# A change to a kernel

A Trainium2 kernel in raw Bass. Each change is traced through the code before it is run; then its result is given, and at the end why.

## The inputs

From the reference program:

~~~python
kernel_name = 'mk_recurrent_d2_jaxref_r8_9f4800'
~~~

The reference program's inputs, by name, type and shape:

~~~text
L0_attn_in_features: float32 [4, 1024, 128]
L0_attn_W_q: float32 [128, 128]
L0_attn_W_k: float32 [128, 128]
L0_attn_W_v: float32 [128, 128]
L0_attn_W_o: float32 [128, 128]
L0_ffn_W1: float32 [512, 128]
L0_ffn_b1: float32 [512]
L0_ffn_W2: float32 [128, 512]
L0_ffn_b2: float32 [128]
L0_ffn_scale: float32 []
L1_attn_Wq: float32 [128, 128]
L1_attn_Wk: float32 [128, 128]
L1_attn_Wv: float32 [128, 128]
L1_attn_Wg: float32 [128, 128]
L1_ffn_router_w: float32 [8, 128]
L1_ffn_router_b: float32 [8]
L1_ffn_fc1_w: float32 [8, 512, 128]
L1_ffn_fc1_b: float32 [8, 512]
L1_ffn_fc2_w: float32 [8, 128, 512]
L1_ffn_fc2_b: float32 [8, 128]
L1_ffn_layer_scale: float32 [8, 128]
~~~

## The kernel

This version passes the check below. Parts that the changes do not touch are left out, as marked.

~~~python
from contextlib import ExitStack
import numpy as np
import concourse.bass as bass
from concourse import mybir
F32 = mybir.dt.float32
BF16 = mybir.dt.bfloat16
I32 = mybir.dt.int32
ALU = mybir.AluOpType
ACT = mybir.ActivationFunctionType
AX = mybir.AxisListType
P = 128
B, S, D = 4, 1024, 128
# ... lines 13 to 15 left out
HALF = 512
FF = 512
FC = FF // P
# ... lines 19 to 49 left out
class Space:
# ... lines 51 to 57 left out
    def sb(self, name, shape, dt=F32):
        return self.stack.enter_context(self.nc.sbuf_tensor(name, shape, dt))
    def psum(self, name):
        return self.stack.enter_context(self.nc.psum_tensor(name, [P, 8, HALF], F32))
    def sem(self, name):
        return self.stack.enter_context(self.nc.semaphore(name))
def slot_width(slot):
    c, jt = slot
    return HALF * (c + 1) - max(HALF * c, P * jt)
def max_width(t, c):
    return min(HALF, P * (t + 1) - HALF * c)
def packs(w):
# ... lines 70 to 76 stand in the diff
            score(i)
        for part in range(2):
            for _, _, causal in both:
                if causal:
                    causal(i, part)
class Groups:
    def __init__(self, m):
# ... lines 84 to 89 left out
        self.max_done, self.max_read = m.sem("max_doneB"), m.sem("max_readB")
# ... lines 91 to 93 left out
    def fill_maximum(self, nc, s, unit, bank, done):
        heads, t, c = unit
        w, (choose, hide, _) = max_width(t, c), self.masks
        rows = lambda hq: slice(ROWS * (hq % 2), ROWS * (hq % 2) + ROWS)
        def score(i):
            r, a, to = rows(heads[i]), heads[i] // 2, w * i
            ins = nc.tensor.matmul(bank[:, to:to + w], self.q[r, s, a, t * P:t * P + P],
                                   self.k[r, s, a, HALF * c:HALF * c + w], start=True, stop=(c < t // 4))
            if c < t // 4:
                ins.then_inc(done, 1)
        def causal(i, part):
            r, to = rows(heads[i]), w * (i + 1)
            ins = nc.tensor.matmul(bank[:, to - P + ROWS * part:to], choose[r, part, :], hide[r, part, ROWS * part:P],
                                   start=False, stop=(part == 1))
            if part == 1 and i == len(heads) - 1:
                ins.then_inc(done, 1)
        return len(heads), score, None if c < t // 4 else causal
    def read_maximum(self, nc, par, unit, bank):
        heads, t, c = unit
        w = max_width(t, c)
        table, col = (self.mx, t) if c == 0 else (self.mx2, t - 4)
        if len(heads) == 1:
            dst, src = table[:, par, heads[0] % 2, heads[0] // 2, col:col + 1], bank[:, 0:w]
        else:
            dst, src = table[:, par, heads[0] % 2, :, col], bank[:, 0:2 * w].rearrange("p (a w) -> p a w", w=w)
        return nc.vector.tensor_reduce(dst, src, AX.X, ALU.max)
# ... lines 120 to 122 left out
        for half in range(2):
# ... lines 124 to 127 left out
        for half in range(2):
# ... lines 129 to 133 left out
class SecondLayer:
    def __init__(self, m, kept_until):
# ... lines 136 to 143 left out
        self.headT, self.last_out = m.sb("headTC", [P, S]), m.sb("last_outC", [P, HALF])
        self.stat, self.mom, self.held = m.sb("statC", [P, NT, 6]), m.sb("momC", [P, NT, 2]), m.sb("heldC", [P, 1])
        self.var, self.rstd = m.sb("varC", [P, NT]), m.sb("rstdC", [P, NT])
        self.xnT = m.sb("xnTC", [P, 2, S])
        self.x1, self.xn = m.sb("x1C", [P, NT, D]), m.sb("xnC", [P, NT, D])
        names = ("const init den_loaded rden_ready rden_stored in_loaded heads_loaded gated head_ready s_done x1_half x1_ready stats "
                 "moments var_ready rstd_ready xn_ready turned xnT_ready").split()
# ... lines 151 to 162 left out
def store_heads(sp, A, x, c, held, stored):
    b, s = divmod(x, QUADS)
    for hq in range(4):
        sp.dma_start(A["o0"][b, 4 * s + hq, :, c * HALF:(c + 1) * HALF], held[VW * hq:VW * hq + 2 * DH, :]).then_inc(stored[c], 16)
# ... lines 167 to 214 left out
        self.causal, self.before, self.rank = m.sb("causalD", [P, P]), m.sb("beforeR", [P, P], BF16), m.sb("rankR", [P, NE])
# ... lines 216 to 219 left out
class ExpertBuffers:
    def __init__(self, m):
        self.ident = m.sb("identE", [P, P])
        self.x = m.sb("xE", [P, BUFS, SLOT_TILES, ROW])
        self.fc1, self.fc2 = m.sb("fc1E", [P, BUFS, FF]), m.sb("fc2E", [P, BUFS, FC, D])
        self.b1, self.b2, self.ls = m.sb("b1E", [P, BUFS, FC]), m.sb("b2E", [P, BUFS, D]), m.sb("lsE", [P, BUFS, D])
# ... lines 226 to 245 left out
def project_and_ffn(nc, A, groups, kept_until):
    LOW, HIGH = slice(0, P // 2), slice(P // 2, P)
    with Space(nc) as m:
        ps = m.psum("psA")
# ... lines 250 to 252 left out
        w1, w2 = m.sb("w1A", [P, FF]), m.sb("w2A", [P, FC, P])
        b1, b2 = m.sb("b1A", [P, FC]), m.sb("b2A", [P, D])
        scale = m.sb("scaleA", [P, 1])
        first = m.sb("firstA", [P, 8 * D])
        eps, power = m.sb("epsA", [P, NT]), m.sb("powA", [P, NT])
        warm = m.sb("warmA", [P, NT])
        x = m.sb("xA", [P, NT, D])
        stat, mom, held = m.sb("statA", [P, NT, 6]), m.sb("momA", [P, NT, 2]), m.sb("heldA", [P, 1])
        var, rstd, shift = m.sb("varA", [P, NT]), m.sb("rstdA", [P, NT]), m.sb("shiftA", [P, NT])
        xn, xnT = m.sb("xnA", [P, NT, D]), m.sb("xnTA", [P, 2, S])
# ... lines 263 to 269 stand in the diff
        vaug = m.sb("vaugA", [P, 2, NT, H, VC])
        u = m.sb("uA", [P, 2, NT, D])
        loaded, ready = m.sem("constA"), m.sem("initA")
        x_loaded, stats, moments = m.sem("x_loadedA"), m.sem("statsA"), m.sem("momentsA")
        var_ready, rstd_ready, shift_ready, xn_ready = (m.sem(n) for n in ("var_readyA", "rstd_readyA", "shift_readyA", "xn_readyA"))
        turned, xnT_ready = m.sem("turnedA"), m.sem("xnT_readyA")
        projected, v_done, v_kept = m.sem("projectedA"), m.sem("v_doneA"), m.sem("v_keptA")
        first_moved, odd_ready, w_ready = m.sem("first_movedA"), m.sem("odd_readyA"), m.sem("w_readyA")
        terms_ready, roped_ready = m.sem("terms_readyA"), m.sem("roped_readyA")
        hi_ready, rest_ready = m.sem("hi_readyA"), m.sem("rest_readyA")
        mid_ready, lo_ready = m.sem("mid_readyA"), m.sem("lo_readyA")
# ... lines 281 to 287 stand in the diff
        fours = [slice(4 * half, 4 * half + 4) for half in range(2)]
        with nc.Block() as block:
            @block.sync
            def _(sp):
                def load(b):
                    sp.dma_start(x[:, :, :], A["x"][b].rearrange("(t p) c -> p t c", p=P)).then_inc(x_loaded, 16)
                def store_parts(b, name, part):
# ... lines 295 to 339 left out
            def _(dve):
# ... lines 341 to 349 left out
                def rope(b, half):
                    dve.wait_ge(roped_ready, 2 * b + half + 1)
                    dve.wait_ge(projected, 2 * b + half + 1)
                    for j in range(2):
                        V.tensor_tensor(terms[:, half, 2 * j, :], ps[:, 4 + j, :], cos[:, halves[half]], ALU.mult)
                        for source, target in ((LOW, HIGH), (HIGH, LOW)):
                            ins = V.tensor_tensor(terms[target, half, 2 * j + 1, :], ps[source, 4 + j, :], sin[source, halves[half]],
                                                  ALU.mult)
                    ins.then_inc(terms_ready, 1)
                def weights(b):
# ... lines 360 to 374 stand in the diff
                    if half == 0 and b >= 2:
                        dve.wait_ge(stored[b % 2], 16 * STORES * (b // 2))
# ... lines 377 to 382 stand in the diff
                    V.memset(aug[:, i, :], float(i)).then_inc(ready, 1)
                statistics(0)
                groups.clear(V, groups.q)
                groups.clear(V, groups.k)
                dve.wait_ge(loaded, 16 * (len(consts) + 2))
                for b in range(B):
                    if b:
                        add_bias(b - 1, 0)
# ... lines 391 to 409 stand in the diff
                pool.sem_inc(roped_ready, 2)
                def deviation(b):
                    pool.wait_ge(moments, NT * (b + 1))
                    nc.gpsimd.tensor_scalar(shift[:, :], mom[:, :, 0], -1.0, None, ALU.mult).then_inc(shift_ready, 1)
                    nc.gpsimd.tensor_tensor(var[:, :], mom[:, :, 1], eps[:, :], ALU.add).then_inc(var_ready, 1)
                    pool.wait_ge(var_ready, b + 1)
                    nc.gpsimd.tensor_tensor(rstd[:, :], var[:, :], power[:, :], ALU.pow).then_inc(rstd_ready, 1)
# ... lines 417 to 419 left out
                def rope(b, half):
                    pool.wait_ge(terms_ready, 2 * b + half + 1)
                    for j in range(2):
                        ins = nc.gpsimd.tensor_tensor(roped[:, j, halves[half]], terms[:, half, 2 * j, :],
                                                      terms[:, half, 2 * j + 1, :], ALU.add)
                    ins.then_inc(roped_ready, 1)
                def remainder(b, half):
                    pool.wait_ge(hi_ready, 2 * b + half + 1)
                    for j in range(2):
                        ins = nc.gpsimd.tensor_tensor(rest[:, j, halves[half]], roped[:, j, halves[half]],
                                                      hi[:, b % 2, j, halves[half]], ALU.subtract)
                    ins.then_inc(rest_ready, 1)
                def last_part(b, half):
                    pool.wait_ge(mid_ready, 2 * b + half + 1)
                    for j in range(2):
                        ins = nc.gpsimd.tensor_tensor(lo[:, b % 2, j, halves[half]], rest[:, j, halves[half]],
                                                      mid[:, b % 2, j, halves[half]], ALU.subtract)
# ... lines 437 to 450 left out
            def _(act):
# ... lines 452 to 464 left out
                def columns(b):
                    for half in range(2):
                        act.wait_ge(turned, 2 * b + half + 1)
                        nc.scalar.copy(xnT[:, b % 2, halves[half]], ps[:, 4 + half, :]).then_inc(xnT_ready, 1)
# ... lines 469 to 475 left out
                def first_part(b, half):
                    act.wait_ge(roped_ready, 2 * b + half + 3)
                    nc.scalar.copy(hi[:, b % 2, :, halves[half]], roped[:, :, halves[half]]).then_inc(hi_ready, 1)
                def second_part(b, half):
                    act.wait_ge(rest_ready, 2 * b + half + 1)
                    nc.scalar.copy(mid[:, b % 2, :, halves[half]], rest[:, :, halves[half]]).then_inc(mid_ready, 1)
                def gelu(b, half):
                    for c in range(FC):
                        act.wait_ge(h_done, 2 * FC * b + FC * half + c + 1)
                        if half == 1 and c == 0:
                            act.wait_ge(u_done, 2 * b + 1)
# ... lines 487 to 512 left out
            @block.tensor
            def _(pe):
                def turn_rows(b):
                    for t in range(NT):
                        pe.wait_ge(xn_ready, NT * b + t + 1)
                        ins = nc.tensor.transpose(ps[:, 4 + t // 4, (t % 4) * P:(t % 4) * P + P], xn[:, t, :], ident[:, :])
                        if t % 4 == 3:
                            ins.then_inc(turned, 1)
                def project(b, half):
                    for j in range(2):
                        ins = nc.tensor.matmul(ps[:, 4 + j, :], w_proj[:, j, :], xnT[:, b % 2, halves[half]], start=True, stop=True)
                    ins.then_inc(projected, 1)
                def values(b):
                    for t in range(NT):
                        ins = nc.tensor.matmul(ps[:, 6 + t // 4, (t % 4) * P:(t % 4) * P + P], xnT[:, b % 2, t * P:t * P + P],
                                               w_proj[:, 2, :], start=True, stop=True)
                        if t % 4 == 3:
                            ins.then_inc(v_done, 1)
                def two_maxima(n):
# ... lines 532 to 568 stand in the diff
                    feed_forward(b, 0)
# ... lines 570 to 580 stand in the diff
def attention(nc, A, groups, second, kept_until):
    NQ = B * QUADS
    slots = [(0, 0), (0, 1), (0, 3), (0, 2), (1, 0), (1, 2), (1, 4), (1, 5), (1, 3), (1, 7), (1, 6), (1, 1)]
    units = MAX_UNITS
    steps = [(j, heads) for j, slot in enumerate(slots) for heads in packs(slot_width(slot))]
    assert [max_width(t, c) for _, t, c in units[16:] + units[:16]] == [slot_width(slots[j]) for j, _ in steps]
    UNITS, SLOTS_B = len(units), len(slots)
# ... lines 588 to 593 left out
        first = [(x + 2, g) for g in range(AHEAD)]
        after = [(x + 1, g) for g in range(AHEAD, UNITS)] + first[:DELAY] + [(x + 1, None)] + first[DELAY:]
# ... lines 596 to 599 left out
    assert order[:EARLY] == [(0, g) for g in range(EARLY)]
# ... lines 601 to 610 left out
    with Space(nc) as m:
        ps = m.psum("psB")
# ... lines 613 to 622 left out
        out = [m.sb("outB", [P, HALF]), second.last_out]
        v = m.sb("vB", [P, QUADS, NT * 4 * VC + VW - VC])
        probs = m.sb("probsB", [P, DEEP, HALF])
# ... lines 626 to 628 left out
        max_done, max_read, combined, split = groups.max_done, groups.max_read, m.sem("combinedB"), m.sem("splitB")
# ... lines 630 to 632 left out
        halves = [slice(HALF * i, HALF * i + HALF) for i in range(2)]
        fours = [slice(4 * i, 4 * i + 4) for i in range(2)]
        half = [slice(ROWS * i, ROWS * i + ROWS) for i in range(2)]
        with nc.Block() as block:
            @block.sync
            def _(sp):
                def load_values(x):
                    b, s = divmod(x, QUADS)
                    sp.dma_start(v[:, s, 0:NT * 4 * VC].rearrange("p (t f) -> p t f", t=NT), A["v0"][b].rearrange(
                        "p (t f) -> p t f", t=NT)[:, :, s * 4 * VC:(s + 1) * 4 * VC]).then_inc(in_loaded[s], 16)
# ... lines 643 to 661 left out
                for x in range(GROUPS_AHEAD + 1):
                    load_values(x)
                sp.wait_ge(max_read, place_of[0, None] + 1)
                place(0)
                for x in range(GROUPS_AHEAD + 1, QUADS):
                    groups.load_first(sp, A, 0, x)
                    load_values(x)
                for x in range(NQ):
# ... lines 670 to 676 left out
                    if x + 1 < NQ:
                        sp.wait_ge(max_read, place_of[x + 1, None] + 1)
# ... lines 679 to 699 left out
                    if x + QUADS < NQ:
                        sp.wait_ge(pv_done, SLOTS_B * (x + 1))
                        groups.load_first(sp, A, *divmod(x + QUADS, QUADS))
                        load_values(x + QUADS)
            @block.vector
            def _(dve):
# ... lines 706 to 708 left out
                for n, (x, g) in list(enumerate(order))[EARLY:]:
                    if n == EARLY + AHEAD:
# ... lines 711 to 716 left out
                    dve.wait_ge(max_done, n + 1)
                    if g is None:
                        if x >= 2:
                            dve.wait_ge(neg_placed[par], PLACED * (x // 2))
                        nc.vector.tensor_copy(neg[:, par, :], mxb[n % RING][0:64, 0:P]).then_inc(max_read, 1)
                        continue
                    groups.read_maximum(nc, par, units[g], mxb[n % RING]).then_inc(max_read, 1)
                    if g == UNITS - 1:
                        dve.wait_ge(max_read, n + 1)
# ... lines 726 to 729 left out
                for half_of in halves:
# ... lines 731 to 740 left out
                for part, t4 in enumerate(fours):
                    dve.wait_ge(g2["x1_half"], part + 1)
                    nc.vector.tensor_tensor(x1[:, t4, :], x1[:, t4, :], second.x[:, t4, :], ALU.add).then_inc(g2["x1_ready"], 1)
# ... lines 744 to 756 left out
            def _(pool):
# ... lines 758 to 785 left out
                nc.gpsimd.tensor_tensor(second.var[:, :], second.mom[:, :, 1], second.eps[:, :], ALU.add).then_inc(g2["var_ready"], 1)
# ... lines 787 to 789 left out
            def _(act):
# ... lines 791 to 799 left out
                for x in range(NQ):
                    for e, (j, heads) in enumerate(steps):
# ... lines 802 to 812 left out
                        if x == NQ - 1 and e == TURN_AT + 2:
                            for part, half_of in enumerate(halves):
                                act.wait_ge(g2["turned"], part + 1)
                                nc.scalar.copy(second.xnT[:, 0, half_of], ps[:, part, :]).then_inc(g2["xnT_ready"], 1)
                keep(NQ - 1, 1)
            @block.tensor
            def _(pe):
                def turn_over(x):
                    n = place_of[x, None]
                    pe.wait_ge(max_read, n - RING + 1)
                    pe.wait_ge(split, 4 * (x + 1))
                    pe.wait_ge(loaded, 16 + 1)
                    nc.tensor.transpose(mxb[n % RING][0:64, 0:P], parts[:, x % 2, :, :].rearrange("p a r -> p (a r)"),
                                        ident[:, :]).then_inc(max_done, 1)
                def for_maximum(x, g):
                    n = place_of[x, g]
                    s = x % QUADS
                    if n >= RING:
                        pe.wait_ge(max_read, n - RING + 1)
                    if g == 0 and x >= GROUPS_AHEAD:
                        pe.wait_ge(in_loaded[s], LOADS * (x // QUADS + 1))
                    return groups.fill_maximum(nc, s, units[g], mxb[n % RING], max_done)
                def for_products(x, e):
# ... lines 836 to 838 left out
                    i0 = max(HALF * c, P * jt)
# ... lines 840 to 843 left out
                    elif n >= WIDER:
                        pe.wait_ge(max_read, len(order))
# ... lines 846 to 861 left out
                def products(x, j):
# ... lines 863 to 870 left out
                    for hq in range(4):
                        at, heads = next((e, heads) for e, (jj, heads) in enumerate(steps) if jj == j and hq in heads)
                        to = offset(heads, hq, w)
                        ins = nc.tensor.matmul(pv[VW * hq:VW * hq + VW, HALF - w:HALF], v[:, s, VC * (4 * jt + hq):VC * (4 * jt + hq) + VW],
# ... lines 875 to 880 left out
                def output_projection():
                    pe.wait_ge(g2["const"], 16 * 7)
                    pe.wait_ge(max_read, len(order))
# ... lines 884 to 897 left out
                for x, g in prologue[EARLY:]:
                    if g is None:
                        turn_over(x)
                    else:
                        side_by_side(for_maximum(x, g))
                waiting = []
                for x in range(NQ):
                    todo = stream(x)
                    pe.wait_ge(neg_placed[x % 2], PLACED * (x // 2 + 1))
                    for e, (j, heads) in enumerate(steps):
# ... lines 908 to 912 left out
                        side_by_side(*both)
# ... lines 914 to 924 left out
def between_layers(nc, A, groups, L, second, order, kept_until, last_parts):
    with Space(nc) as m:
        ps = m.psum("psC")
# ... lines 928 to 931 left out
        stat, mom, held, var, rstd, xn, xnT = (second.stat, second.mom, second.held, second.var, second.rstd, second.xn, second.xnT)
# ... lines 933 to 936 left out
        terms = m.sb("termsC", [P, 2, 4, HALF])
# ... lines 938 to 947 left out
        halves = [slice(half * HALF, half * HALF + HALF) for half in range(2)]
# ... lines 949 to 951 left out
        with nc.Block() as block:
            @block.sync
            def _(sp):
# ... lines 955 to 964 left out
                def pair(it, last):
                    x1_out = [[as_held(A[n][bass.ds(it * 2 + i + 1, 1)]) for n in ("x1", "xn1")]
                              for i in range(1 if last else 2)]
                    here = [bass.ds(it * 2 + i, 1) for i in range(2)]
                    vd, gd = [as_held(A["v1"][at]) for at in here], [as_held(A["g1"][at]) for at in here]
# ... lines 970 to 979 left out
                    if last:
# ... lines 981 to 988 left out
                    for i in range(2):
# ... lines 990 to 992 left out
                        if not last:
# ... lines 994 to 996 left out
                        if not last or i == 0:
# ... lines 998 to 1006 left out
                        if not last or i == 0:
# ... lines 1008 to 1017 left out
            def _(dve):
# ... lines 1019 to 1023 left out
                def heads(at):
                    dve.wait_ge(g["heads_loaded"], at(LOADS, LOADS))
                    for half, c in enumerate(halves):
                        nc.vector.tensor_tensor(headT[:, c], oT[:, c], scale[:, c], ALU.mult).then_inc(g["head_ready"], 1)
                def residual(at):
# ... lines 1029 to 1035 left out
                    for half, t4 in enumerate(fours):
                        dve.wait_ge(g["x1_half"], at(2, half + 1))
                        nc.vector.tensor_tensor(x1[:, t4, :], x1[:, t4, :], x[:, t4, :], ALU.add).then_inc(g["x1_ready"], 1)
# ... lines 1039 to 1047 left out
                    nc.vector.tensor_scalar(var[:, :], mom[:, :, 1], LN_EPS, None, ALU.add).then_inc(g["var_ready"], 1)
                    nc.vector.tensor_scalar(shift[:, :], mom[:, :, 0], -1.0, None, ALU.mult).then_inc(g["shift_ready"], 1)
                def pair(it, last):
                    for i in range(2):
                        at, ahead = turn(it, i), turn(it, i + 1)
                        def rope(half):
                            dve.wait_ge(g["roped_ready"], at(2, half + 1))
                            dve.wait_ge(g["projected"], at(2, half + 1))
                            for j in range(4):
                                ins = nc.vector.tensor_tensor(terms[:, half, j, :], ps[:, 2 + j, :], tables[:, j, halves[half]],
# ... lines 1058 to 1070 left out
                        nc.vector.tensor_tensor(L[:, NT * b:NT * b + NT, :], ps[:, 0, 0:NT * NE].rearrange("p (t e) -> p t e", e=NE),
                                                b_router[:, None, :].broadcast_to((P, NT, NE)),
                                                ALU.add).then_inc(g["logits_ready"], 1)
# ... lines 1074 to 1083 left out
            def _(pool):
# ... lines 1085 to 1093 left out
                def pair(it, last):
                    for i in range(2):
                        at = turn(it, i)
                        def rope(half):
# ... lines 1098 to 1100 left out
                            for j, ready in ((1, "k_roped"), (0, "roped_ready")):
                                nc.gpsimd.tensor_tensor(roped[:, j, halves[half]], terms[:, half, 2 * j, :],
                                                        terms[:, half, 2 * j + 1, :], ALU.add).then_inc(g[ready], 1)
                        rope(0)
                        if not last or i == 0:
                            deviation(turn(it, i + 1))
                        rope(1)
                        for half, c in enumerate(halves):
# ... lines 1109 to 1112 left out
                        for half, c in enumerate(halves if not last or i == 0 else ()):
# ... lines 1114 to 1121 left out
            def _(act):
# ... lines 1123 to 1125 left out
                def columns(at, i, half):
                    act.wait_ge(g["turned"], at(2, half + 1))
                    nc.scalar.copy(xnT[:, i, halves[half]], ps[:, half, :]).then_inc(g["xnT_ready"], 1)
                def pair(it, last):
                    for i in range(2):
                        at, ahead = turn(it, i), turn(it, i + 1)
                        def first_part(half):
                            act.wait_ge(g["roped_ready"], at(2, half + 3))
                            nc.scalar.copy(hi[i][:, :, halves[half]], roped[:, :, halves[half]]).then_inc(g["hi_ready"], 1)
                        def second_part(half):
                            act.wait_ge(g["rest_ready"], at(2, half + 1))
                            nc.scalar.copy(mid[i][:, :, halves[half]], rest[:, :, halves[half]]).then_inc(g["mid_ready"], 1)
                        if not last or i == 0:
# ... lines 1139 to 1151 left out
                        if not last or i == 0:
# ... lines 1153 to 1160 left out
                        for half in range(2 if not last or i == 0 else 0):
# ... lines 1162 to 1165 left out
                        for half in range(2):
                            act.wait_ge(g["inter_done"], at(2, half + 1))
                            nc.scalar.copy(inter[:, i, halves[half]], ps[:, 4 + half, :]).then_inc(g["inter_kept"], 1)
# ... lines 1169 to 1172 left out
            def _(pe):
# ... lines 1174 to 1188 left out
                def project(b, half):
                    for j in range(4):
                        if b and half == 0 and j >= 2:
                            pe.wait_ge(g["inter_kept"], 2 * b + j - 2)
                        ins = nc.tensor.matmul(ps[:, 2 + j, :], w_proj[:, j, :], xnT[:, b % 2, halves[half]], start=True, stop=True)
                    ins.then_inc(g["projected"], 1)
# ... lines 1195 to 1203 left out
                def by_token(b, j):
                    for t in range(NT):
                        if j == 1 and t % 4 == 0:
                            pe.wait_ge(g["v_kept"], 2 * b + t // 4 + 1)
                        ins = nc.tensor.matmul(place(6, t), xnT[:, b % 2, t * P:t * P + P], w_vg[:, j, :], start=True, stop=True)
                        if t % 4 == 3:
                            ins.then_inc(g["vg_done"], 1)
                pe.wait_ge(g["xnT_ready"], 2)
                project(0, 0)
                for b in range(B):
                    it, i = divmod(b, 2)
                    ahead = turn(it, i + 1)
                    pe.wait_ge(g["xnT_ready"], 2 * b + 2)
# ... lines 1217 to 1221 left out
                    project(b, 1)
# ... lines 1223 to 1225 left out
                    for t in range(NT):
                        ins = nc.tensor.matmul(ps[:, 0, t * NE:t * NE + NE], xnT[:, i, t * P:t * P + P], w_router[:, :],
# ... lines 1228 to 1253 left out
                    if b + 1 < B:
                        pe.wait_ge(g["xnT_ready"], 2 * b + 4)
                        project(b + 1, 0)
def routing(nc, A, m, counts, L, order):
    TK = 2 * NTILES
    before, rank, loaded = order.before, order.rank, order.loaded
# ... lines 1260 to 1266 left out
    first = m.sb("firstR", [P, 2, NTILES])
    chosen = m.sb("chosenR", [P, 2, NTILES, NE])
    both, winv = m.sb("bothR", [P, NTILES]), m.sb("winvR", [P, NTILES])
# ... lines 1270 to 1287 left out
    def count_tokens(pe, banks, filled):
# ... lines 1289 to 1291 left out
        nc.tensor.matmul(banks[:, 0:HALF], before[:, :], rhs, start=True, stop=True)
        nc.tensor.matmul(banks[:, HALF:2 * HALF], ones_b[:, :], rhs, start=True, stop=True).then_inc(filled, 1)
    def choose(dve, counts_read, counts_at):
        V = nc.vector
# ... lines 1296 to 1316 left out
        link(V.tensor_reduce(total[:, :], e[:, :, :], AX.X, ALU.add))
# ... lines 1318 to 1325 left out
        for kk in range(2):
# ... lines 1327 to 1341 left out
            if kk == 0:
                ready()
                link(V.scalar_tensor_tensor(p[1][:, :, :], chosen[:, 0], -2.0, p[0][:, :, :], ALU.mult, ALU.add))
                yield
        ready()
        link(V.tensor_tensor(both[:, :], best[:, 0, :], best[:, 1, :], ALU.add))
        yield
        ready()
        link(V.tensor_scalar(both[:, :], both[:, :], TOP_EPS, None, ALU.add))
# ... lines 1351 to 1370 left out
        for x in range(NE):
            ins = V.tensor_tensor_scan(upto[:, :, x], ones[:, :], tile_n[:, :, x], 0.0, ALU.mult, ALU.add)
# ... lines 1373 to 1379 left out
        link(V.tensor_tensor(pos[:, :, :], pos[:, :, :], inside, ALU.add))
# ... lines 1381 to 1385 left out
        link(V.tensor_reduce(own[:, :], pos[:, :, :], AX.X, ALU.add))
# ... lines 1387 to 1392 left out
        link(V.scalar_tensor_tensor(slot[:, :], flat2[1], -float(SLOTS), own[:, :], ALU.mult, ALU.add))
        yield
        ready()
        link(V.tensor_scalar(slot[:, :], slot[:, :], float(NE * SLOTS - NO_SLOT), None, ALU.add))
# ... lines 1397 to 1401 left out
        V.tensor_scalar(flat2[4], slot[:, :], float(NO_SLOT), None, ALU.add).then_inc(routed, 1)
# ... lines 1403 to 1408 left out
class LastBanks:
    def __init__(self, m):
        self.out, self.sums = m.sb("outD", [P, BANKS_KEPT, HALF]), m.sb("sumsD", [P, QUADS, 4 * (NT - 1)])
    def store_inside(self, sp, A, g, stored):
        b, s, first = g // QUADS, g % QUADS, 4 * (g % 2)
# ... lines 1414 to 1426 left out
def retention(nc, A, groups, L, order, expert, kept_until, last_parts, last_banks):
# ... lines 1428 to 1440 left out
        half = (i + 1) % 2
# ... lines 1442 to 1445 left out
    with Space(nc) as m:
        ps = m.psum("psD")
# ... lines 1448 to 1455 left out
        counts = m.sb("countsD", [P, 2, HALF])
# ... lines 1457 to 1460 left out
        cleared, v_loaded = m.sem("clearedD"), [m.sem(f"v_loadedD{i}") for i in range(2)]
# ... lines 1462 to 1470 left out
            return 4 * (group // 2) - (1 if group % 2 == 0 else 0)
        def scores_before(beat):
            return beat + (1 if beat > COUNT_AT else 0)
        def masked_at(tile):
            return PIECES * (tile // NT) + (2, 6, 11, 15)[tile % NT // 2] + 1
        with nc.Block() as block:
            @block.sync
# ... lines 1478 to 1484 stand in the diff
                kept_until.wait_second(sp)
                load_values(1)
                sp.dma_start(token[:, :, :], A["token"].rearrange("b p k -> p b k")).then_inc(x_loaded, 16)
                for b in range(B):
                    if b == 2:
                        sp.wait_ge(last_parts.ready, 1)
# ... lines 1491 to 1494 left out
                for n in range(BANKS):
# ... lines 1496 to 1515 left out
                    if n % (4 * QUADS) == 0 and n and n // (4 * QUADS) + 1 < B:
                        sp.wait_ge(po_done, 2 * n)
                        load_values(n // (4 * QUADS) + 1)
            @block.vector
            def _(dve):
                V = nc.vector
                route = choose(dve, score_read, COUNT_AT + 1)
                def add_magnitudes(n, s, units):
                    src, at = piece_bank[n % PIECE_RING], 0
                    for hq, t in units:
                        unit = 4 * (t - 1) + hq
                        ins = V.tensor_reduce(sums[:, s, unit:unit + 1], src[:, at:at + P * t], AX.X, ALU.add,
# ... lines 1528 to 1564 left out
            def _(pool):
# ... lines 1566 to 1576 left out
                    b, kk, t = i // (2 * NT), i // NT % 2, i % NT
                    pool.indirect_dma_start(A["slot_x"], bass.IndirectOffsetOnAxis(ap=index[:, kk, NT * b + t:NT * b + t + 1], axis=0),
                                            x[b][:, kk, t, :], None, bounds_check=ALL_SLOTS - 1, oob_is_err=False).then_inc(scattered, 16)
                label_rows()
                for i in range(2 * NT * B):
                    pool.wait_ge(piece_read, PIECES * FIRST_SCATTER + PIECES // SCATTERS * i + 1)
                    scatter(i)
# ... lines 1584 to 1589 stand in the diff
                    nc.scalar.activation(src, src, ACT.Abs, accum_out=sums[:, s, unit:unit + 1]).then_inc(score_read, 1)
                def keep_counts(n):
                    act.wait_ge(score_filled, n + 1)
                    nc.scalar.copy(counts[:, :, :].rearrange("p b f -> p (b f)"), score[n % SCORE_RING]).then_inc(score_read, 1)
                def magnitude(tile):
                    act.wait_ge(piece_read, masked_at(tile))
                    if tile == 0:
# ... lines 1597 to 1628 left out
            def _(pe):
# ... lines 1630 to 1634 left out
                def wide_part(n, s, hq, t, part):
                    r, cols = rows_of(hq % 2), slice(HALF * part, min(HALF * part + HALF, P * t))
# ... lines 1637 to 1660 left out
                def inside(tile):
# ... lines 1662 to 1664 left out
                    if tile % (NT * QUADS) == 0:
                        pe.wait_ge(v_loaded[b % 2], 16 * (b // 2 + 1))
# ... lines 1667 to 1720 left out
def experts_and_finish(nc, A, groups, expert, kept_until, last_parts, last_banks):
# ... lines 1722 to 1724 left out
    GELUS = 2 * FC
    with Space(nc) as m:
        ps = m.psum("psE")
# ... lines 1728 to 1733 left out
        xT, hT = m.sb("xTE", [P, 2, SLOTS]), m.sb("hTE", [P, FC, SLOTS])
# ... lines 1735 to 1759 left out
        with nc.Block() as block:
# ... lines 1761 to 1810 left out
            def _(pe):
# ... lines 1812 to 1831 left out
                for e in range(NE):
# ... lines 1833 to 1850 left out
                    for t in range(SLOT_TILES):
                        at = last_at[t] if e == NE - 1 else ps[:, 6 + t // 4, (t % 4) * P:(t % 4) * P + P]
                        for c in range(FC):
                            ins = nc.tensor.matmul(at, hT[:, c, t * P:t * P + P], fc2[:, i, c, :], start=(c == 0), stop=(c == FC - 1))
# ... lines 1855 to 1893 left out
            def _(dve):
                V = nc.vector
                V.memset(warm[:, :], 0.0).then_inc(den_step, 1)
                def add_retention(b):
# ... lines 1898 to 1900 left out
                    V.tensor_tensor(outT[:, :], inter[:, b % 2, :], intra[:, b % 2, :], ALU.add).then_inc(summed, 1)
                def denominators(b):
# ... lines 1903 to 1910 left out
                    V.tensor_tensor(later, later, sums[:, b % 2].rearrange("p q u h -> p u q h"), ALU.add).then_inc(den_step, 1)
# ... lines 1912 to 1924 left out
                def mean_squares(b):
# ... lines 1926 to 1929 left out
                    V.tensor_reduce(ms[:, :], sq[:, :, :].rearrange("p t (h d) -> p (t h) d", d=DH), AX.X,
                                    ALU.add).then_inc(ret_step, 1)
                    dve.wait_ge(ret_step, first + 2)
                    V.tensor_scalar(ms[:, :], ms[:, :], 1.0 / DH, RMS_EPS, ALU.mult, ALU.add).then_inc(ret_step, 1)
                def gate_retention(b):
# ... lines 1935 to 1942 left out
                    V.tensor_scalar(square[:, :], square[:, :], -0.5, 1.5, ALU.mult, ALU.add).then_inc(ret_step, 1)
# ... lines 1944 to 1952 left out
                def add_bias(e, part):
# ... lines 1954 to 1959 left out
                    V.tensor_tensor(y[:, t4, :], ps[:, 6 + part, 0:n * D].rearrange("p (t c) -> p t c", c=D),
                                    b2[:, e % BUFS, None, :].broadcast_to((P, n, D)), ALU.add).then_inc(y_biased, 1)
                def weigh(e, part):
# ... lines 1963 to 1975 left out
                    for t in range(t4.start, t4.stop):
                        V.scalar_tensor_tensor(z[:, e % 2, t, :], scaled[:, t, :], x[:, e % BUFS, t, D:D + 1], shared[:, e % 2, t, :],
                                               ALU.mult, ALU.add).then_inc(z_ready, 1)
                def last_expert():
# ... lines 1980 to 1987 left out
                    for t in range(SLOT_TILES):
                        dve.wait_ge(y_done, first + t + 1)
                        V.tensor_tensor(y[:, t, :], last_at[t], b2[:, i, :], ALU.add).then_inc(y_biased, 1)
# ... lines 1991 to 1993 left out
                        V.scalar_tensor_tensor(z[:, at, t, :], scaled[:, t, :], x[:, i, t, D:D + 1], shared[:, at, t, :],
                                               ALU.mult, ALU.add).then_inc(z_ready, 1)
# ... lines 1996 to 2012 left out
                def join(b):
                    dve.wait_ge(rows_in[b], rows_before[b] + 32)
                    V.tensor_tensor(rows[0][:, b], rows[0][:, b], rows[1][:, b], ALU.add).then_inc(moe_ready, 1)
                def result(b):
# ... lines 2017 to 2020 left out
                    for half, t4 in enumerate(fours):
                        dve.wait_ge(prod_ready, 2 * b + half + 1)
                        V.tensor_tensor(res[:, b, t4, :], rows[1][:, b, t4, :], x1[:, b, t4, :], ALU.add).then_inc(done, 1)
# ... lines 2024 to 2031 left out
        groups, order, logits, kept_until = Groups(m), TokenOrder(m), m.sb("logits", [P, NTILES, NE]), KeptUntil(m)
# ... lines 2033 to 2075 left out
def layouts(inp):
# ... lines 2077 to 2079 left out
    chunks = lambda w: np.ascontiguousarray(w.T.reshape(FC, P, -1).transpose(1, 0, 2))
    x = t["L0_attn_in_features"]
    wq, wk, wv = (t["L0_attn_W_" + n].T for n in "qkv")
    q1, k1, v1, g1 = (t["L1_attn_W" + n] for n in "qkvg")
    return {
# ... lines 2085 to 2087 left out
        "b1c": t["L0_ffn_b1"].reshape(FC, P).T, "b2": t["L0_ffn_b2"][None, :],
        "scale": t["L0_ffn_scale"].reshape(1, 1),
        "w_outT": t["L0_attn_W_o"].T,
        "w_proj1": np.stack([q1, q1[:, swap], k1, k1[:, swap]], axis=1), "w_vg1": np.stack([v1, g1], axis=1),
        "w_routerT": t["L1_ffn_router_w"].T, "b_router": t["L1_ffn_router_b"][None, :],
        "fc1T": t["L1_ffn_fc1_w"].transpose(0, 2, 1),
        "fc2T": t["L1_ffn_fc2_w"].transpose(0, 2, 1).reshape(NE, FC, P, D).transpose(0, 2, 1, 3),
        "fc1_b": t["L1_ffn_fc1_b"].reshape(NE, FC, P).transpose(0, 2, 1),
        "fc2_b": t["L1_ffn_fc2_b"], "ls": t["L1_ffn_layer_scale"],
    }
SCRATCH = {
    "q0": ([B, ROWS0, H, S], BF16), "k0": ([B, ROWS0, H, S], BF16), "v0": ([B, P, NT * H * VC], F32), "first": ([B, 1, 8 * D], F32),
    "u": ([B + 1, S, D], F32), "o0": ([B, H, 2 * DH, S], F32), "rden": ([B, H, S], F32),
    "x1": ([B, P, NT * D], F32), "xn1": ([B, P, NT * D], F32), "v1": ([B, P, NT * D], F32), "g1": ([B, P, NT * D], F32),
# ... lines 2102 to 2107 left out
    A = {n: nc.dram_tensor(n, a.shape, mybir.dt.from_np(a.dtype), kind="ExternalInput").ap() for n, a in arrays.items()}
    for n, (shape, dt) in SCRATCH.items():
        A[n] = nc.dram_tensor(n, shape, dt).ap()
# ... lines 2111 to 2120 left out
~~~

## The check

Each version is built for the chip and then run in the instruction-level simulator with its race detector on. The run must end, and the outputs must be finite and agree with the reference within bounds. A version can fail by a data race, a semaphore race, a deadlock, NaN or inf, wrong values, a read of memory that it has not written, or a refusal by the build. The simulator fills memory that was never written with NaN and refuses most reads of bytes that still belong to an earlier tile. The race detector takes semaphore waits and drains, with what follows from them, as order. Queue order serves between TensorE's matmuls and transposes, except in the row-tile case below; on another engine it does not order a compute instruction's write after an earlier compute instruction's read, whatever the distance. It also counts as data races, when nothing orders them, two engines on one PSUM bank and 32-partition quadrant, reads included; two matmuls from different row tiles of one tiling mode into one bank and quadrant; and two Pool instructions in which different Q7 cores both read or both write the same 16 partitions, the cores being counted from each operand's start partition. A wait on an engine's compute instruction covers its earlier compute instructions. Most reads of SBUF or PSUM bytes last written under another tensor's name are refused, padding included.

## Change 1, to the kernel above

~~~diff
--- before.py
+++ after.py
@@ -70,7 +70,7 @@
     return [(0, 2), (1, 3)] if 2 * w <= HALF else [(hq,) for hq in range(4)]
 MAX_TILES = [(2, 0), (4, 0), (0, 0), (1, 0), (5, 0), (3, 0), (6, 1), (4, 1), (5, 1), (6, 0), (7, 0), (7, 1)]
 MAX_UNITS = [(tuple(hq ^ 1 for hq in heads), t, c) for t, c in MAX_TILES for heads in packs(max_width(t, c))]
-EARLY = 24
+EARLY, EARLIEST = 32, 8
 def side_by_side(*both):
     for i in range(both[0][0]):
         for _, score, _ in both:
@@ -263,7 +263,7 @@
         terms = m.sb("termsA", [P, 2, 4, HALF])
         roped, rest = m.sb("ropedA", [P, 2, S]), m.sb("restA", [P, 2, S])
         odd = m.sb("oddA", [P, 8])
-        w1e, w2e = m.sb("w1eA", [P, FF]), m.sb("w2eA", [P, FC, P])
+        w1e, w2e = m.sb("w1eA", [P, 2, FF]), m.sb("w2eA", [P, 2, FC, P])
         hT = m.sb("hTA", [P, FC, HALF])
         aug = m.sb("augA", [2 * H, 2, S], BF16)
         hi, mid, lo = (m.sb(n, [P, 2, 2, S], BF16) for n in ("hiA", "midA", "loA"))
@@ -281,7 +281,7 @@
         h_done, gelu_done, u_done, u_ready = (m.sem(n) for n in ("h_doneA", "gelu_doneA", "u_doneA", "u_readyA"))
         stored, aug_stored = kept_until.rows_stored, m.sem("aug_storedA")
         STORES = 15
-        early_banks = [ps[:, i, :] for i in (0, 1, 4, 5)]
+        early_bank = [ps[:, n % 2, :] for n in range(EARLIEST)] + [ps[:, (0, 1, 4, 5)[n % 4], :] for n in range(EARLIEST, EARLY)]
         consts = [(ident, A["ident"]), (w_proj, A["w_proj0"]), (cos, A["cos0"]), (sin, A["sin0"]),
                   (w1, A["w1T"]), (w2, A["w2T"]), (b1, A["b1c"])]
         halves = [slice(half * HALF, half * HALF + HALF) for half in range(2)]
@@ -360,15 +360,15 @@
                     dve.wait_ge(xnT_ready, 2 * b + 1)
                     V.tensor_scalar(odd[:, :], xnT[:, b % 2, 2:18:2], scale[:, 0:1], None, ALU.mult).then_inc(odd_ready, 1)
                     dve.wait_ge(first_moved, 32 * (b + 1))
-                    if b:
-                        dve.wait_ge(u_done, 2 * b)
+                    if b >= 2:
+                        dve.wait_ge(u_done, 2 * b - 2)
                     dve.wait_ge(odd_ready, b + 1)
                     for j in range(4):
                         c = slice(j * P, j * P + P)
-                        V.scalar_tensor_tensor(w1e[:, c], first[:, c], odd[:, j:j + 1], w1[:, c], ALU.mult, ALU.add)
+                        V.scalar_tensor_tensor(w1e[:, b % 2, c], first[:, c], odd[:, j:j + 1], w1[:, c], ALU.mult, ALU.add)
                     for j in range(4):
                         o = slice(j * 32, j * 32 + 32)
-                        ins = V.scalar_tensor_tensor(w2e[:, :, o], first[:, HALF + j * P:HALF + j * P + P].rearrange("p (r q) -> p q r", q=FC),
+                        ins = V.scalar_tensor_tensor(w2e[:, b % 2, :, o], first[:, HALF + j * P:HALF + j * P + P].rearrange("p (r q) -> p q r", q=FC),
                                                      odd[:, 4 + j:5 + j], w2[:, :, o], ALU.mult, ALU.add)
                     ins.then_inc(w_ready, 1)
                 def add_bias(b, half):
@@ -377,6 +377,10 @@
                     dve.wait_ge(u_done, 2 * b + half + 1)
                     V.tensor_tensor(u[:, b % 2, fours[half], :], ps[:, 6 + half, :].rearrange("p (t c) -> p t c", c=D),
                                     b2[:, None, :].broadcast_to((P, 4, D)), ALU.add).then_inc(u_ready, 1)
+                def read_early(first, last):
+                    for n in range(first, last):
+                        dve.wait_ge(groups.max_done, n + 1)
+                        groups.read_maximum(nc, 0, MAX_UNITS[n], early_bank[n]).then_inc(groups.max_read, 1)
                 V.memset(eps[:, :], LN_EPS).then_inc(ready, 1)
                 V.memset(power[:, :], -0.5).then_inc(ready, 1)
                 for i in range(2):
@@ -391,19 +395,18 @@
                     if b == 0:
                         weights(b)
                     rope(b, 0)
+                    if b:
+                        weights(b)
                     if b + 1 < B:
                         statistics(b + 1)
+                    if b == B - 1:
+                        read_early(0, EARLIEST)
                     if b:
                         add_bias(b - 1, 1)
-                        weights(b)
                     rope(b, 1)
-                def read_early(first, last):
-                    for n in range(first, last):
-                        dve.wait_ge(groups.max_done, n + 1)
-                        groups.read_maximum(nc, 0, MAX_UNITS[n], early_banks[n % 4]).then_inc(groups.max_read, 1)
-                read_early(0, EARLY // 2)
+                read_early(EARLIEST, EARLIEST + 12)
                 add_bias(B - 1, 0)
-                read_early(EARLY // 2, EARLY)
+                read_early(EARLIEST + 12, EARLY)
                 add_bias(B - 1, 1)
             @block.gpsimd
             def _(pool):
@@ -532,37 +535,42 @@
                     if n == 0:
                         pe.wait_ge(groups.masks_loaded, 48)
                         pe.wait_ge(groups.loaded[0], 64)
-                    if n == 2:
+                    if n == EARLIEST + 2:
                         pe.wait_ge(terms_ready, 2 * B)
-                    if n >= 4:
-                        pe.wait_ge(groups.max_read, n - 2)
-                    side_by_side(*(groups.fill_maximum(nc, 0, MAX_UNITS[i], early_banks[i % 4], groups.max_done) for i in (n, n + 1)))
+                    if n:
+                        pe.wait_ge(groups.max_read, n if n <= EARLIEST else n - 2)
+                    side_by_side(*(groups.fill_maximum(nc, 0, MAX_UNITS[i], early_bank[i], groups.max_done) for i in (n, n + 1)))
                 def feed_forward(b, half):
                     first = 2 * FC * b + FC * half
                     for c in range(FC):
+                        if b == B - 2 and half == 1 and c % 2:
+                            two_maxima(c - 1)
                         if b == B - 1 and half == 1:
-                            two_maxima(8 + 2 * c)
+                            two_maxima(EARLIEST + 8 + 2 * c)
                         if first + c >= 2:
                             pe.wait_ge(gelu_done, first + c - 1)
-                        nc.tensor.matmul(ps[:, 2 + c % 2, :], w1e[:, c * P:c * P + P], xnT[:, b % 2, halves[half]],
+                        nc.tensor.matmul(ps[:, 2 + c % 2, :], w1e[:, b % 2, c * P:c * P + P], xnT[:, b % 2, halves[half]],
                                          start=True, stop=True).then_inc(h_done, 1)
                     if b == half == 0:
                         pe.wait_ge(terms_ready, 1)
                         project(0, 1)
                     pe.wait_ge(v_kept, 2 * b + half + 1)
                     for t in range(4):
+                        if b == B - 2 and half == 1 and t % 2:
+                            two_maxima(4 + t - 1)
                         if b == B - 1:
-                            two_maxima(16 * half + 2 * t)
+                            two_maxima(EARLIEST + 16 * half + 2 * t)
                         for c in range(FC):
                             if t == 0:
                                 pe.wait_ge(gelu_done, first + c + 1)
                             ins = nc.tensor.matmul(ps[:, 6 + half, t * P:t * P + P], hT[:, c, t * P:t * P + P],
-                                                   w2e[:, c, :], start=(c == 0), stop=(c == FC - 1))
+                                                   w2e[:, b % 2, c, :], start=(c == 0), stop=(c == FC - 1))
                     ins.then_inc(u_done, 1)
                 pe.wait_ge(loaded, 16 * (len(consts) + 2))
                 turn_rows(0)
+                pe.wait_ge(xnT_ready, 1)
+                project(0, 0)
                 pe.wait_ge(xnT_ready, 2)
-                project(0, 0)
                 values(0)
                 for b in range(B):
                     pe.wait_ge(w_ready, b + 1)
@@ -570,11 +578,12 @@
                     if b + 1 < B:
                         pe.wait_ge(terms_ready, 2 * b + 2)
                         turn_rows(b + 1)
-                        pe.wait_ge(xnT_ready, 2 * b + 4)
+                        pe.wait_ge(xnT_ready, 2 * b + 3)
                         project(b + 1, 0)
                     feed_forward(b, 1)
                     if b + 1 < B:
                         pe.wait_ge(terms_ready, 2 * b + 3)
+                        pe.wait_ge(xnT_ready, 2 * b + 4)
                         project(b + 1, 1)
                         pe.wait_ge(u_ready, 2 * b + 2)
                         values(b + 1)
@@ -1478,7 +1487,6 @@
             def _(sp):
                 def load_values(b):
                     sp.dma_start(v[:, b % 2, :, 0:D], A["v1"][b].rearrange("p (t c) -> p t c", c=D)).then_inc(v_loaded[b % 2], 16)
-                load_values(0)
                 for s in range(GROUPS_AHEAD, QUADS):
                     groups.load_second(sp, A, 0, s)
                 last_parts.store(sp, A, "mid", last_parts.mid)
@@ -1584,6 +1592,7 @@
                 pool.wait_ge(scattered, 16 * 2 * NT * B)
             @block.scalar
             def _(act):
+                act.dma_start(v[:, 0, :, 0:D], A["v1"][0].rearrange("p (t c) -> p t c", c=D)).then_inc(v_loaded[0], 16)
                 def add_wide(n, s, hq, t):
                     act.wait_ge(score_filled, n + 1)
                     src, unit = score[n % SCORE_RING][:, 0:P * t], 4 * (t - 1) + hq
~~~

### Trace

1. The diff, hunk by hunk.
- `EARLY` goes from 24 to 32 and `EARLIEST = 8` is new.
- `w1e`, `w2e` gain a dimension of 2, indexed by `b % 2`.
- `early_banks` becomes the list `early_bank`: banks 0,1 for n = 0..7, then banks 0,1,4,5 for n = 8..31.
- `weights(b)`: its `u_done` wait becomes `2 * b - 2` for b >= 2, and its writes go to copy `b % 2`.
- `read_early` moves up. The DVE loop runs `weights(b)` before `statistics(b + 1)` and `add_bias(b - 1, 1)`, and `read_early(0, 8)` runs at b = 3.
- `two_maxima`: new waits on `max_read` and `terms_ready`.
- `feed_forward`: extra `two_maxima` calls at b = 2, half 1; the matmuls read copy `b % 2`.
- PE prologue: `project(0, 0)` now follows `xnT_ready` 1 instead of 2.
- PE loop: `project(b + 1, 0)` now follows `xnT_ready` 2b+3 instead of 2b+4; 2b+4 is awaited before `project(b + 1, 1)`.
- Retention: the first load of `v` moves from the sync queue to the scalar queue, same semaphore `v_loaded[0]`.

2. Unit count. The widths of `MAX_TILES` are 384, 512, 128, 256, 512, 512, 384, 128, 256, 512, 512, 512. Widths above 256 give 4 units, the others 2: 4+4+2+2+4+4+4+2+2+4+4+4 = 40. `EARLY` = 32 stays inside the list. The assert on `order[:EARLY]` and the body under `if n == EARLY + AHEAD` rest on lines left out.

3. Do the early banks get reused too soon? Trip n = 2 writes banks 0,1 after `max_read` >= 2, so units 0 and 1 are read. n = 8 waits for 8, so units 6 and 7 are read. n = 10 writes banks 4,5 after `max_read` >= 8 and `terms_ready` >= 8, the last rope read of those banks. n = 12 writes banks 0,1 after 10, so units 8 and 9 are read. n = 30 writes 4,5 after 28, covering units 26 and 27. Closed by `pe.wait_ge(groups.max_read, n if n <= EARLIEST else n - 2)`.

4. Are the calls consecutive? At b = 2, half 1: c = 1 and 3 give n = 0, 2; t = 1 and 3 give n = 4, 6. At b = 3, half 0: t = 0..3 gives 8, 10, 12, 14. In half 1: c gives 16..22, t gives 24..30. All 32 units appear once.

5. Does PE at b = 2, half 1 deadlock with DVE? `two_maxima(2)` needs `max_read` 2, from `read_early(0, 8)` in DVE trip b = 3. Before it DVE runs `add_bias(2, 0)` (`u_done` 5, from `feed_forward(2, 0)`), `rope(3, 0)` (`projected` 7, from `project(3, 0)`, issued before `feed_forward(2, 1)`) and `weights(3)` (`u_done` 4, `xnT_ready` 7). None needs `feed_forward(2, 1)` in the printed lines. The queue that raises `first_moved` and the place of the group 0 load are left out, so these stay open.

6. Are the doubled weights safe? `weights(2)` writes copy 0, last read at b = 0, whose `u_done` is 2; it waits for 2. `weights(3)` writes copy 1, read at b = 1, and waits for 4. Every w1e matmul of those batches precedes that increment on the PE. Closed. Growth is 2 KiB for each of the two buffers per partition, small.

7. The relaxed projection, operand side. `project(0, 0)` reads `xnT[:, 0, halves[0]]`, written by the first copy in `columns(0)`, which raises `xnT_ready` to 1. For b + 1 = 1 the count after half 0 is 3 = 2*0+3. For b + 1 = 3 it is 7 = 2*2+3. The SBUF operand is ordered.

8. The relaxed projection, output side. `turn_rows` puts tiles 0..3 in bank 4 and tiles 4..7 in bank 5 through `ps[:, 4 + t // 4, ...]`. ACT drains them by `nc.scalar.copy(xnT[:, b % 2, halves[half]], ps[:, 4 + half, :])`: half 0 reads bank 4, half 1 reads bank 5. `project(b, half)` writes `ps[:, 4 + j, :]` for j = 0 and 1, both banks whichever half it is given.
Does anything hold the j = 1 matmul until ACT has read bank 5? In the prologue, PE issues `turn_rows(0)`, waits `xnT_ready` 1, then writes banks 4 and 5. The value 1 covers ACT's read of bank 4 only. ACT's read of bank 5 follows `act.wait_ge(turned, 2)` and is signalled by `xnT_ready` 2. PE's wait for 2 now comes after `project(0, 0)`. Nothing orders PE's write of bank 5 against ACT's read of it.

9. Could another wait supply the order? Inside `project` there is no wait. At b = 0 the only ones before it are `loaded`, `xn_ready` and `xnT_ready` 1. The first comes from the constants, the second precedes the transposes, and neither follows from ACT's second copy. In later trips `terms_ready` 2b+2 is awaited before `turn_rows(b + 1)`, so it too precedes the copy in question; the wait for 2b+4 stands after `feed_forward(b, 1)`. The race recurs for b + 1 = 1, 2, 3.

10. The consequence. The Trainium skill's PSUM page states that a TensorE write and a ScalarE read in one bank and quadrant at once is a `PSUM_COLLISION`, and that engines must be kept apart by semaphore. Here the bytes are the same, all 512 columns of bank 5 in all four quadrants. If PE arrives first, `xnT` half 1 would receive projections instead of transposed rows, yet the unordered pair is itself the fault.

11. Remaining places. The new `act.dma_start` into `v[:, 0, :, 0:D]` is a plain DMA from the scalar queue, which the Trainium skill allows as HWDGE. It is the first statement of the ACT program; `v_loaded[0]` still gets 16 for batch 0. Batch 2's load into the same slot is behind `po_done`, and PE waits `16 * (b // 2 + 1)`. Where the other columns of `v` are written is left out, but they are outside 0:D. For `values(0)`, the wait on 2 still precedes its reads of half 1. `project(b + 1, 1)` has both `terms_ready` 2b+3, after the first rope read banks 4 and 5, and `xnT_ready` 2b+4.

12. Weighing. The open orders on left-out queues are only possible faults. The bank 5 conflict between the j = 1 matmul of `project(0, 0)` and ACT's copy of half 1 is certain from printed lines, occurs in the first batch, and has no ordering wait on any schedule. The forecast is a data race on PSUM bank 5.

Verdict before the run: it fails with a data race (chance of passing: 3 in 100).

### Result

The version failed with a data race.

~~~text
PsumBankConflict: PSUM bank conflict (core 0): Activation READ(psA) and the earlier PE WRITE(psA) both use PSUM bank 5, partitions 0-31, and nothing orders them: the earlier instruction is PE instruction #10 and engine Activation is only synchronized with PE instructions through #8.
Prior Instruction I-785 :  PE Matmult out=[dt.float32@psA_set+2560:[[4096, 128], [1, 512]]] in=[dt.float32@xnTA_set:[[2048, 128], [1, 512]], dt.float32@w_projA_set+128:[[384, 128], [1, 128]]] start_tensor_calc=True stop_tensor_calc=True tile_size=(128, 128) tile_position=(0, 0)  update:S[projectedA]++1
Current Instruction I-587 : ACT TensorCopy wait:S[turnedA]>=2 out=[dt.float32@xnTA_set+512:[[2048, 128], [1, 512]]] in=[dt.float32@psA_set+2560:[[4096, 128], [1, 512]]]  update:S[xnT_readyA]++1
~~~

## Trying a fix

Step 8 found it: PE #10, I-785, is the j = 1 matmul writing psA+2560, bank 5, `w_projA`+128; I-587 is ACT's half 1 copy, `turnedA` >= 2. Step 9 extends it to later batches. Only j = 1 needs the count `2 * b + 2`, so the wait belongs inside `project`.

~~~diff
--- before.py
+++ after.py
@@ -524,4 +524,6 @@
                 def project(b, half):
                     for j in range(2):
+                        if half == 0 and j == 1:
+                            pe.wait_ge(xnT_ready, 2 * b + 2)
                         ins = nc.tensor.matmul(ps[:, 4 + j, :], w_proj[:, j, :], xnT[:, b % 2, halves[half]], start=True, stop=True)
                     ins.then_inc(projected, 1)
~~~

The wait puts every bank 5 projection of half 0 after ACT's copy of half 1, while j = 0 still needs only the first copy. Both transposes are issued before `project`, and the kernel before the change waited for the same count there, so a new deadlock is unlikely. The remaining risk is a fault hidden so far, mainly the left-out place of the group 0 load against the maxima now issued at b = 2. Chance of passing: 84 in 100.

The patched version passed the check.

The run confirms that with `if half == 0 and j == 1` the bank 5 pair is ordered and no hidden fault shows; the patched version was not run on a chip. The patch cures the fault. It gives up the overlap of the j = 1 projection with ACT's second copy, and, since the wait stands in the PE queue, `feed_forward(b, 1)` behind it is held until that copy too; the j = 0 projection still needs only the first copy. The forecast's "Both transposes are issued" is false: `turn_rows` issues eight, of which two raise `turned`. No printed place needs the same mend.

## Why change 1 failed

The deciding rule is that two engines on one PSUM bank and quadrant need an order, which the check states and which the Trainium skill's PSUM page gives for the chip. Before the change, `pe.wait_ge(xnT_ready, 2)` stood before `project(0, 0)` and the wait for `2 * b + 4` before `project(b + 1, 0)`. A chip could be harmed too: by that page, overlap raises `PSUM_COLLISION` and corrupts reads. A matmul landing first would also destroy the transposed rows (not run).

The trace in hindsight. Step 8 decided it, by setting the two banks written by `project` against the single copy that `xnT_ready` 1 covers; step 9 excluded any other ordering wait. Step 1 is loose where it calls the waits of `two_maxima` on `max_read` and `terms_ready` new: both stood there before, and the change alters the trips at which they are made and the count awaited on `max_read`. The message confirms the first-batch pair; the recurrence for b + 1 = 1, 2, 3 follows from the printed waits but was not shown by a run. The patched version keeps the early maxima, the doubled `w1e` and `w2e` and the moved `v` load, so its pass settles, for the simulator, the doubts left open in steps 2, 5 and 11, which touched left-out lines: the `EARLY` assert, a deadlock over `first_moved` or the group 0 load, and the other columns of `v`.

To carry over. When a wait before a matmul is lowered because its SBUF operand is ready earlier, list every PSUM bank that the matmuls write and check that the lower value, or another wait ahead of the matmul, covers the last access to each bank by another engine in the quadrants written.
